# A change to a kernel

A Trainium2 kernel in raw Bass. Each change is traced through the code before it is run; then its result is given, and at the end why.

## The inputs

The reference program's inputs, by name, type and shape:

~~~text
x: float32 [8, 128, 256]
ctx_1024: float32 [8, 128, 128]
L0_xattn_Wq: float32 [256, 2048]
L0_xattn_Wk: float32 [128, 2048]
L0_xattn_Wv: float32 [128, 2048]
L0_xattn_Wo: float32 [2048, 256]
L0_xattn_gq: float32 [128]
L0_xattn_gk: float32 [128]
L0_ffn_gate_W_packed: int32 [2048, 128]
L0_ffn_gate_scales: float32 [2048, 8]
L0_ffn_up_W_packed: int32 [2048, 128]
L0_ffn_up_scales: float32 [2048, 8]
L0_ffn_down_W_packed: int32 [256, 1024]
L0_ffn_down_scales: float32 [256, 64]
~~~

## The kernel

This version passes the check below. Parts that the changes do not touch are left out, as marked.

~~~python
from contextlib import ExitStack
import concourse.bass as bass
from concourse import mybir
from concourse.alu_op_type import AluOpType as ALU
ACT = mybir.ActivationFunctionType
AX_X = mybir.AxisListType.X
F32 = mybir.dt.float32
F16 = mybir.dt.float16
BF16 = mybir.dt.bfloat16
I32 = mybir.dt.int32
U16 = mybir.dt.uint16
P = 128
B, T, DIM = 8, 128, 256
CD = 128
H, D = 16, 128
INNER = H * D
MLP = 2048
BLK = 32
KD = DIM // P
HG = 4
NG = H // HG
NS = B * NG
CH = MLP // (2 * P)
HT = 512
EPS = 1e-5
S_X = 2.0 ** 8
S_W = 2.0 ** 10
S_C = 2.0 ** 7
S_M = 2.0 ** 10
S_Q = 2.0 ** 6
S_K = 2.0 ** 8
S_P = 2.0 ** 10
S_U = 2.0 ** 7
S_F = 2.0 ** 5
S_I = 2.0 ** 3
S_QQ = 2.0 ** 3
FP4_BIAS = 2.0 ** 14
def part(view, n, shape):
    names = "abcd"[:len(shape)]
    sizes = dict(zip(names, shape))
    return view[:, 0:n].rearrange(f"p ({' '.join(names)}) -> p {' '.join(names)}", **sizes)
def need(eng, sem, value):
    if value > 0:
        eng.wait_ge(sem, value)
def xattn_ffn(nc, x, ctx, ctx_t, wq, wk, wv_t, wo, gq, gk, packed, scales, out):
    with ExitStack() as stack:
        def sb(name, shape, dt):
            return stack.enter_context(nc.sbuf_tensor(name, shape, dt))
        def sem(name):
            return stack.enter_context(nc.semaphore(name))
        bank = [stack.enter_context(nc.psum_tensor(f"bank{i}", [P, 512], F32)) for i in range(8)]
# ... lines 52 to 55 left out
        wq_lo = sb("wq_lo", [P, KD, INNER], F16)
        wk_hi = sb("wk_hi", [P, INNER], F16)
        wk_lo = sb("wk_lo", [P, INNER], F16)
        ct_hi = sb("ct_hi", [P, B * T], F16)
        ct_lo = sb("ct_lo", [P, B * T], F16)
        cx_hi = sb("cx_hi", [P, B * CD], F16)
        cx_lo = sb("cx_lo", [P, B * CD], F16)
        m_hi = sb("m_hi", [P, H, DIM], F16)
        m_lo = sb("m_lo", [P, H, DIM], F16)
        ident = sb("ident", [P, P], F32)
        ones = sb("ones", [P, 1], F16)
        ones_b = sb("ones_b", [P, 1], BF16)
        zeros = sb("zeros", [P, P], F16)
        mhalf = sb("mhalf", [P, B], F32)
        gains = sb("gains", [P, 3], F32)
        NF = CH * 3 * DIM
        stage = sb("stage", [P, 2 * NF], F32)
        wq_f = part(stage[:, 0:4096], 4096, (KD, INNER))
        wk_f = stage[:, 4096:6144]
        wv_f = stage[:, 6144:8192]
        wo_f = stage[:, 8192:12288]
        codes = stage[:, 0:NF].bitcast(I32)
        scale_f = stage[:, NF:2 * NF]
        ffn = sb("ffn", [P, 4 * NF], F16)
        wf_hi = ffn[:, 0:2 * NF]
        wf_lo = ffn[:, 2 * NF:4 * NF]
        xn1 = ffn[:, 0:4096].bitcast(F32)
        ct_f = ffn[:, 4096:6144].bitcast(F32)
        cx_f = ffn[:, 6144:8192].bitcast(F32)
        q_ring = sb("q_ring", [P, 2, 2, 512], F16)
        k_ring = sb("k_ring", [P, 2, 2, 512], F16)
        u_ring = sb("u_ring", [P, 2, 2, 512], F16)
        pt_ring = sb("pt_ring", [P, 2, 2, 512], F16)
        q_sq = sb("q_sq", [P, 512], F32)
        q_sq_lo = sb("q_sq_lo", [P, 512], F16)
        k_sq = sb("k_sq", [P, HG, T], F32)
        kn = sb("kn", [P, 2, 512], F32)
        prob = sb("prob", [P, 2, 512], F32)
        pn = sb("pn", [P, 2, 512], F32)
        kms = sb("kms", [P, 4, HG], F32)
        kss = sb("kss", [P, 4, HG], F32)
        k_rstd = sb("k_rstd", [P, 4, HG], F32)
        qms = sb("qms", [P, 4, HG], F32)
        q_rstd = sb("q_rstd", [P, 4, HG], F32)
        neg_top = sb("neg_top", [P, 4, HG], F32)
        den = sb("den", [P, 4, HG], F32)
        rden = sb("rden", [P, 4, HG], F32)
        stats = sb("stats", [P, B, 6], F32)
        mean_var = sb("mean_var", [P, B, 2], F32)
        var_eps = sb("var_eps", [P, B], F32)
        rstd = sb("rstd", [P, B], F32)
        ln2_raw = sb("ln2_raw", [P, 6], F32)
        ln2_small = sb("ln2_small", [P, 4], F32)
        xn2 = sb("xn2", [P, DIM], F32)
        CW = 3 * DIM
        code16 = sb("code16", [P, CW], U16)
        sign16 = sb("sign16", [P, CW], U16)
        sc_hi = sb("sc_hi", [P, CW], BF16)
        sc_lo = sb("sc_lo", [P, CW], F16)
        q_sq_hi = q_sq[:, :].bitcast(BF16).rearrange("p (n two) -> p n two", two=2)[:, :, 1]
        def code_chunk(c):
            return codes[:, c * CW:c * CW + CW].bitcast(U16)
        x_in = [sem(f"x_in{i}") for i in range(2)]
        W_NAMES = ("ct_a", "wk0", "wq0", "wk1", "wq1", "wk2", "wq2", "wk3", "wq3", "cx_a", "ct_b", "cx_b",
                   "wv", "wo0", "wo1")
        w_in = {n: sem(f"{n}_in") for n in W_NAMES}
        gains_in, codes_in, scales_in = sem("gains_in"), sem("codes_in"), sem("scales_in")
        out_done = sem("out_done")
        const_done, gain_done = sem("const_done"), sem("gain_done")
        dve_self = sem("dve_self")
        pool_self = sem("pool_self")
        w_hi = sem("w_hi")
        lo_done = {n: sem(f"{n}_lo_done") for n in W_NAMES[:-3]}
        ln_var, ln_rstd, ln_norm = sem("ln_var"), sem("ln_rstd"), sem("ln_norm")
        ln_turned, ln_hi, ln_lo = sem("ln_turned"), sem("ln_hi"), sem("ln_lo")
        m_prod, m_hi_done, m_lo_done = sem("m_prod"), sem("m_hi_done"), sem("m_lo_done")
        k_proj, k_turned, q_proj, q_sumsq = sem("k_proj"), sem("k_turned"), sem("q_proj"), sem("q_sumsq")
        scores, p_turned, mixed, out_proj = sem("scores"), sem("p_turned"), sem("mixed"), sem("out_proj")
        k_squared, kt_hi, q_squared = sem("k_squared"), sem("kt_hi"), sem("q_squared")
        exps, pt_hi = sem("exps"), sem("pt_hi")
        k_summed, k_meansq, k_normed, kt_lo = sem("k_summed"), sem("k_meansq"), sem("k_normed"), sem("kt_lo")
        q_meansq, q_lo, topped, neg_topped = sem("q_meansq"), sem("q_lo"), sem("topped"), sem("neg_topped")
        q_sq_split = sem("q_sq_split")
        rden_done, pt_lo, u_hi, u_lo = sem("rden_done"), sem("pt_lo"), sem("u_hi"), sem("u_lo")
        residual = sem("residual")
        k_rstd_done, q_rstd_done, p_normed = sem("k_rstd_done"), sem("q_rstd_done"), sem("p_normed")
        coded, signed, joined = sem("coded"), sem("signed"), sem("joined")
        sc_hi_done, sc_lo_done = sem("sc_hi_done"), sem("sc_lo_done")
        hi_decoded, decoded = sem("hi_decoded"), sem("decoded")
        ln2_stats, ln2_mean, ln2_var, ln2_rstd = (sem(f"ln2_{n}") for n in ("stats", "mean", "var", "rstd"))
        ln2_norm, ln2_turned, ln2_hi, ln2_lo = (sem(f"ln2_{n}") for n in ("norm", "turned", "hi", "lo"))
        gate_up, gelued, hidden, h_hi, h_lo = (sem(n) for n in ("gate_up", "gelued", "hidden", "h_hi", "h_lo"))
        down, summed, y_done = sem("down"), sem("summed"), sem("y_done")
        def head_piece(w, g):
            return w[..., 512 * g:512 * g + 512]
        splits = [("ct_a", ct_f[:, 0:2 * T], ct_hi[:, 0:2 * T], ct_lo[:, 0:2 * T], S_C)]
        for g in range(NG):
            splits.append((f"wk{g}", head_piece(wk_f, g), head_piece(wk_hi, g), head_piece(wk_lo, g), S_W))
            splits.append((f"wq{g}", head_piece(wq_f, g), head_piece(wq_hi, g), head_piece(wq_lo, g), S_W))
        splits += [("cx_a", cx_f[:, 0:2 * CD], cx_hi[:, 0:2 * CD], cx_lo[:, 0:2 * CD], S_C),
                   ("ct_b", ct_f[:, 2 * T:], ct_hi[:, 2 * T:], ct_lo[:, 2 * T:], S_C),
                   ("cx_b", cx_f[:, 2 * CD:], cx_hi[:, 2 * CD:], cx_lo[:, 2 * CD:], S_C)]
        order = {piece[0]: n for n, piece in enumerate(splits)}
        GPSIMD_LOWS = ("wq2", "wq3")
        MG = H // 2
        FIRST, LAST = -3, NS + 4
        def valid(t):
            return 0 <= t < NS
        def batch_end(t):
            return 0 <= t < NS - NG and t % NG == NG - 1
        def heads(view):
            return view.rearrange("p (h n) -> p h n", h=HG)
        S_BANK, T_BANK, U_BANK, K_BANK, Q_BANK, O_BANK, R_BANK = (bank[0], bank[1]), *bank[2:8]
        M_BANK = (O_BANK, U_BANK)
        def top(t):
            return R_BANK[:, 8 + HG * (t % 2):8 + HG * (t % 2) + HG]
        LN_PARTS = [(0, 2), (2, 4), (4, 6), (6, 8)]
        def turn_view(s):
            b = S_BANK[(s - 1) % 2] if s < NS else R_BANK
            return b[:, 0:256].rearrange("p (k t) -> p k t", k=KD)
        def ln_view(n):
            if n == 0:
                return U_BANK[:, :].rearrange("p (k t) -> p k t", k=KD), slice(0, 2 * T)
            return turn_view(n + 1), slice(T * (n + 1), T * (n + 2))
        def ln2_view(b):
            return turn_view(NG * b + 10)
        def ln_slot(s):
            return s - 1 if 2 <= s < B else None
        TILES = [(c0 + dc, half, i) for c0 in range(0, CH, 2) for half in range(2) for dc in range(2)
                 for i in range(2)]
        NU = len(TILES)
        GATE, UP = (4, 5), (0, 1)
        SUM = (2, 3, 7, 6)
        def sum_tile(half, t):
            return bank[SUM[2 * half + t // 2]][:, DIM * (t % 2):DIM * (t % 2) + DIM]
        def first_tile(half):
            return next(u for u, x in enumerate(TILES) if x[1] == half)
        def last_tile(half):
            return max(u for u, x in enumerate(TILES) if x[1] == half)
        def slot_part(s):
            for c, base in ((0, 8), (1, 19), (2, 30)):
                if base <= s < base + 6:
                    return c, s - base
            return None
        def slot_weights(s):
            for c, base in ((0, 11), (1, 23)):
                if base <= s < base + 12:
                    return c, (s - base) // 2, (s - base) % 2
            return None
        PART_TILE = {3: 2, 4: 8, 5: 11, 6: 16, 7: 19}
        def tile_parts(u):
            for c, base in PART_TILE.items():
                if base <= u < base + 3:
                    return [(c, 2 * (u - base)), (c, 2 * (u - base) + 1)]
            return []
        block = stack.enter_context(nc.Block())
        @block.sync
        def _(sp):
            x_v = x.rearrange("(b t) n -> t b n", t=T)
            wo_v = wo.rearrange("(h d) n -> d h n", d=D)
            wq_v = wq.rearrange("(k p) n -> p k n", p=P)
            def load(name, dst, src):
                sp.dma_start(dst, src).then_inc(w_in[name], 16)
            def load_wk(g):
                load(f"wk{g}", head_piece(wk_f, g), head_piece(wk, g))
            def load_wq(g):
                load(f"wq{g}", head_piece(wq_f, g), head_piece(wq_v, g))
            def load_wo(i):
                load(f"wo{i}", part(wo_f[:, 2048 * i:2048 * i + 2048], 2048, (8, DIM)),
                     wo_v[:, 8 * i:8 * i + 8, :])
            load("ct_a", ct_f[:, 0:2 * T], ctx_t[:, 0:2 * T])
            load_wk(0)
            load_wq(0)
            load_wk(1)
            load_wq(1)
            load_wk(2)
            load("wv", wv_f, wv_t)
            load_wo(0)
            load_wq(2)
            load_wk(3)
            load_wq(3)
            sp.dma_start(x_sb[:, 2:B, :], x_v[:, 2:B, :]).then_inc(x_in[1], 16)
            cx_v = ctx.rearrange("(b t) c -> t b c", t=T)
            load("cx_a", part(cx_f, 2 * CD, (2, CD)), cx_v[:, 0:2, :])
            load_wo(1)
            load("ct_b", ct_f[:, 2 * T:], ctx_t[:, 2 * T:])
            load("cx_b", part(cx_f[:, 2 * CD:], (B - 2) * CD, (B - 2, CD)), cx_v[:, 2:B, :])
            for g in range(NG):
                sp.wait_ge(lo_done[f"wk{g}"], 1)
                sp.wait_ge(lo_done[f"wq{g}"], 1)
            sp.dma_start(codes, packed).then_inc(codes_in, 16)
            sp.wait_ge(m_prod, MG)
            for i in range(8):
                sp.dma_start(scale_f[16 * i:16 * i + 16, :],
                             scales[i:i + 1, :].broadcast_to([16, NF])).then_inc(scales_in, 16)
            out_v = out.rearrange("(b t) n -> t b n", t=T)
            for b in range(B):
                sp.wait_ge(y_done, b + 1)
                sp.dma_start(out_v[:, b, :], x_sb[:, b, :]).then_inc(out_done, 16)
            sp.wait_ge(out_done, 16 * B)
        @block.gpsimd
        def _(pool):
            nc.gpsimd.memset(ident[:, :], 0.0).then_inc(pool_self, 1)
            nc.gpsimd.memset(mhalf[:, :], -0.5).then_inc(pool_self, 1)
            nc.gpsimd.memset(ones[:, :], 1.0).then_inc(pool_self, 1)
            nc.gpsimd.memset(ones_b[:, :], 1.0).then_inc(pool_self, 1)
            nc.gpsimd.memset(zeros[:, :], 0.0).then_inc(pool_self, 1)
            pool.wait_ge(pool_self, 5)
            nc.gpsimd.affine_select(out=ident[:, :], in_=ident[:, :], compare_op=ALU.not_equal, fill=1.0,
                                    base=0, pattern=[[-1, P]], channel_multiplier=1).then_inc(const_done, 1)
            def ln_root(n):
                pool.wait_ge(ln_var, n + 1)
                a, b = LN_PARTS[n]
                nc.gpsimd.tensor_tensor(rstd[:, a:b], var_eps[:, a:b], mhalf[:, a:b], ALU.pow).then_inc(ln_rstd, 1)
            def ln_norm_tile(t):
                pool.wait_ge(ln_rstd, t // 2 + 1)
                nc.gpsimd.tensor_scalar(xn1[:, DIM * t:DIM * t + DIM], x_sb[:, t, :], mean_var[:, t, 0:1],
                                        rstd[:, t:t + 1], ALU.subtract, ALU.mult).then_inc(ln_norm, 1)
            def low(piece):
                name, src, hi, lo, _ = splits[order[piece]]
                pool.wait_ge(w_hi, order[piece] + 1)
                nc.gpsimd.tensor_tensor(lo, src, hi, ALU.subtract).then_inc(lo_done[name], 1)
            def normalise_weights(t):
                pool.wait_ge(rden_done, t + 1)
                need(pool, p_turned, t - 1)
                nc.gpsimd.tensor_tensor(
                    heads(pn[:, t % 2, :]), heads(prob[:, t % 2, :]),
                    rden[:, t % 4, :].unsqueeze(2).broadcast_to([P, HG, T]), ALU.mult).then_inc(p_normed, 1)
            def square_low(t):
                pool.wait_ge(q_squared, t + 1)
                need(pool, q_sumsq, t)
                nc.gpsimd.tensor_tensor(q_sq_lo[:, :], q_sq[:, :], q_sq_hi, ALU.subtract).then_inc(q_sq_split, 1)
            def key_root(t):
                pool.wait_ge(k_meansq, t + 1)
                nc.gpsimd.tensor_tensor(k_rstd[:, t % 4, :], kms[:, t % 4, :], mhalf[:, 0:HG],
                                        ALU.pow).then_inc(k_rstd_done, 1)
            def query_root(t):
                pool.wait_ge(q_meansq, t + 1)
                nc.gpsimd.tensor_tensor(q_rstd[:, t % 4, :], qms[:, t % 4, :], mhalf[:, 0:HG],
                                        ALU.pow).then_inc(q_rstd_done, 1)
            def ln2_root(b):
                pool.wait_ge(ln2_var, b + 1)
                nc.gpsimd.tensor_tensor(ln2_small[:, 3:4], ln2_small[:, 2:3], mhalf[:, 0:1],
                                        ALU.pow).then_inc(ln2_rstd, 1)
            def ln2_norm_tile(b):
                pool.wait_ge(ln2_rstd, b + 1)
                need(pool, ln2_turned, b)
                nc.gpsimd.tensor_scalar(xn2[:, :], x_sb[:, b, :], ln2_small[:, 0:1], ln2_small[:, 3:4],
                                        ALU.subtract, ALU.mult).then_inc(ln2_norm, 1)
            def weights(c, n, a=0, b=DIM):
                w, sc = ((wf_hi, sc_hi), (wf_lo, sc_lo))[n // 3]
                if n == 0 and a == 0:
                    if c == 0:
                        pool.wait_ge(ln_turned, B - 1)
                    pool.wait_ge(joined, 2 * c + 2)
                    pool.wait_ge(sc_hi_done, c + 1)
                if n == 3 and a == 0:
                    pool.wait_ge(sc_lo_done, c + 1)
                k = slice(DIM * (n % 3) + a, DIM * (n % 3) + b)
                mags = code_chunk(c).bitcast(F16).rearrange("p (two n) -> p two n", two=2)
                dst = w[:, c * 2 * CW:c * 2 * CW + 2 * CW].rearrange("p (two n) -> p two n", two=2)
                ins = nc.gpsimd.tensor_tensor(dst[:, :, k], mags[:, :, k],
                                              sc[:, k].unsqueeze(1).broadcast_to([P, 2, b - a]), ALU.mult)
                if n == 2 and b == DIM:
                    ins.then_inc(hi_decoded, 1)
                if n == 5 and b == DIM:
                    ins.then_inc(decoded, 1)
            ln_root(0)
            for s in range(FIRST, LAST):
                if valid(s - 1):
# ... lines 326 to 354 left out
        def _(act):
# ... lines 356 to 358 left out
            def split(piece):
                name, src, hi, lo, scale = splits[order[piece]]
                act.wait_ge(w_in[name], 16)
                ins = nc.scalar.activation(hi, src, ACT.Copy, scale=scale)
                if name in GPSIMD_LOWS:
                    ins = nc.scalar.activation(src, src, ACT.Copy, scale=scale)
                ins.then_inc(w_hi, 1)
            def ln_high(n):
                act.wait_ge(ln_turned, n + 1)
                src, t = ln_view(n)
                nc.scalar.activation(xt_hi[:, :, t], src, ACT.Copy, scale=S_X).then_inc(ln_hi, 1)
            def m_high(i):
                act.wait_ge(m_prod, i + 1)
                nc.scalar.activation(m_hi[:, 2 * i:2 * i + 2, :],
                                     M_BANK[i % 2][:, :].rearrange("p (h n) -> p h n", h=2),
                                     ACT.Copy, scale=S_M).then_inc(m_hi_done, 1)
            def weights_high(t):
                act.wait_ge(p_turned, t + 1)
                need(act, mixed, t - 1)
                nc.scalar.activation(pt_ring[:, t % 2, 0, :], T_BANK[:, :], ACT.Copy, scale=S_P).then_inc(pt_hi, 1)
            def mix_high(t):
                act.wait_ge(mixed, t + 1)
                need(act, out_proj, t - 1)
                nc.scalar.activation(u_ring[:, t % 2, 0, :], U_BANK[:, :], ACT.Copy,
                                     scale=S_U / (S_C * S_P)).then_inc(u_hi, 1)
            def exponentials(t):
                act.wait_ge(neg_topped, t + 1)
                need(act, p_normed, t - 1)
                for i in range(HG):
                    h = slice(T * i, T * i + T)
                    ins = nc.scalar.activation(prob[:, t % 2, h], S_BANK[t % 2][:, h], ACT.Exp,
                                               scale=q_rstd[:, t % 4, i:i + 1], bias=neg_top[:, t % 4, i:i + 1],
                                               accum_out=den[:, t % 4, i:i + 1])
                ins.then_inc(exps, 1)
            def keys_high(t):
                act.wait_ge(k_turned, t + 1)
                need(act, scores, t - 1)
                nc.scalar.activation(k_ring[:, t % 2, 0, :], T_BANK[:, :], ACT.Copy, scale=S_K).then_inc(kt_hi, 1)
            def square_keys(t):
                act.wait_ge(k_proj, t + 1)
                need(act, k_summed, t)
                nc.scalar.activation(k_sq[:, :, :].rearrange("p h d -> p (h d)"), K_BANK[:, :],
                                     ACT.Square, scale=1.0 / (S_W * S_C)).then_inc(k_squared, 1)
            def queries_high(t):
                act.wait_ge(q_proj, t + 1)
                need(act, scores, t - 1)
                nc.scalar.activation(q_ring[:, t % 2, 0, :], Q_BANK[:, :], ACT.Copy,
                                     scale=gains[:, 2:3])
            def square_queries(t):
                act.wait_ge(q_proj, t + 1)
                need(act, q_sumsq, t)
                nc.scalar.activation(q_sq[:, :], Q_BANK[:, :], ACT.Square,
                                     scale=S_QQ / (S_W * S_X)).then_inc(q_squared, 1)
            def ln2_high(b):
                act.wait_ge(ln2_turned, b + 1)
                nc.scalar.activation(xt_hi[:, :, T * b:T * b + T], ln2_view(b), ACT.Copy,
                                     scale=S_X).then_inc(ln2_hi, 1)
            def scales_high(c):
                if c == 0:
                    act.wait_ge(scales_in, 16 * 8)
                need(act, hi_decoded, c)
                need(act, sc_lo_done, c)
                nc.scalar.activation(sc_hi[:, :], scale_f[:, c * CW:c * CW + CW], ACT.Copy,
                                     scale=S_F * FP4_BIAS).then_inc(sc_hi_done, 1)
            def gelu(u):
                act.wait_ge(gate_up, u + 1)
                if u < 2:
                    act.wait_ge(p_normed, NS - 1 + u)
                else:
                    act.wait_ge(hidden, u - 1)
                nc.scalar.activation(prob[:, u % 2, :], bank[GATE[u % 2]][:, :], ACT.Gelu_apprx_tanh,
                                     scale=1.0 / (S_F * S_X)).then_inc(gelued, 1)
            def hidden_high(u):
                act.wait_ge(hidden, u + 1)
                if u < 2:
                    act.wait_ge(mixed, NS - 1 + u)
                else:
                    act.wait_ge(down, u - 1)
                nc.scalar.activation(pt_ring[:, u % 2, 0, :], bank[UP[u % 2]][:, :], ACT.Copy).then_inc(h_hi, 1)
            for piece in ("ct_a", "wk0", "wq0", "wk1"):
                split(piece)
# ... lines 440 to 496 left out
        def _(dve):
            link_n = [0]
            def link(ins):
                link_n[0] += 1
                ins.then_inc(dve_self, 1)
                dve.wait_ge(dve_self, link_n[0])
            def ln_stats(n):
                a, b = LN_PARTS[n]
                dve.wait_ge(x_in[min(n, 1)], 16)
                for i in range(a, b):
                    ins = nc.vector.bn_stats(stats[:, i, :], x_sb[:, i, :])
                link(ins)
                for i in range(a, b):
                    ins = nc.vector.bn_aggr(mean_var[:, i, :], stats[:, i, :])
                link(ins)
                nc.vector.tensor_scalar(var_eps[:, a:b], mean_var[:, a:b, 1], EPS, None, ALU.add).then_inc(ln_var, 1)
            def ln_norm_tile(t):
                dve.wait_ge(ln_rstd, 1)
                nc.vector.tensor_scalar(xn1[:, DIM * t:DIM * t + DIM], x_sb[:, t, :], mean_var[:, t, 0:1],
                                        rstd[:, t:t + 1], ALU.subtract, ALU.mult).then_inc(ln_norm, 1)
            def ln_low(n):
                dve.wait_ge(ln_hi, n + 1)
                src, t = ln_view(n)
                nc.vector.scalar_tensor_tensor(out=xt_lo[:, :, t], in0=src, scalar=S_X, in1=xt_hi[:, :, t],
                                               op0=ALU.mult, op1=ALU.subtract).then_inc(ln_lo, 1)
            def split(piece):
                name, src, hi, lo, scale = splits[order[piece]]
                dve.wait_ge(w_hi, order[piece] + 1)
                nc.vector.scalar_tensor_tensor(out=lo, in0=src, scalar=scale, in1=hi, op0=ALU.mult,
                                               op1=ALU.subtract).then_inc(lo_done[name], 1)
            def m_low(i):
                dve.wait_ge(m_hi_done, i + 1)
                nc.vector.scalar_tensor_tensor(
                    out=m_lo[:, 2 * i:2 * i + 2, :], in0=M_BANK[i % 2][:, :].rearrange("p (h n) -> p h n", h=2),
                    scalar=S_M, in1=m_hi[:, 2 * i:2 * i + 2, :], op0=ALU.mult,
                    op1=ALU.subtract).then_inc(m_lo_done, 1)
            q_c2 = (float(D) ** -0.5 / (S_Q * S_K)) ** 2
            k_c2 = (1.0 / (S_W * S_C)) ** 2
            def normalise_keys(t):
                dve.wait_ge(k_rstd_done, t + 1)
                need(dve, k_turned, t - 1)
                nc.vector.tensor_tensor(heads(kn[:, t % 2, :]), heads(K_BANK[:, :]),
                                        k_rstd[:, t % 4, :].unsqueeze(2).broadcast_to([P, HG, D]),
                                        ALU.mult).then_inc(k_normed, 1)
            def row_tops(t):
                dve.wait_ge(scores, t + 1)
                dve.wait_ge(q_sumsq, t + 1)
                nc.vector.reduce_max(top(t), heads(S_BANK[t % 2][:, :]), AX_X).then_inc(topped, 1)
            def negate_tops(t):
                dve.wait_ge(topped, t + 1)
                dve.wait_ge(q_rstd_done, t + 1)
                nc.vector.scalar_tensor_tensor(out=neg_top[:, t % 4, :], in0=top(t), scalar=-1.0,
                                               in1=q_rstd[:, t % 4, :], op0=ALU.mult,
                                               op1=ALU.mult).then_inc(neg_topped, 1)
            def row_sums(t):
                dve.wait_ge(exps, t + 1)
                nc.vector.reciprocal(rden[:, t % 4, :], den[:, t % 4, :]).then_inc(rden_done, 1)
            def weights_low(t):
                dve.wait_ge(pt_hi, t + 1)
                nc.vector.scalar_tensor_tensor(out=pt_ring[:, t % 2, 1, :], in0=T_BANK[:, :], scalar=S_P,
                                               in1=pt_ring[:, t % 2, 0, :], op0=ALU.mult,
                                               op1=ALU.subtract).then_inc(pt_lo, 1)
            def queries_low(t):
                dve.wait_ge(q_squared, t + 1)
                nc.vector.scalar_tensor_tensor(out=q_ring[:, t % 2, 1, :], in0=Q_BANK[:, :], scalar=gains[:, 2:3],
                                               in1=q_ring[:, t % 2, 0, :], op0=ALU.mult,
                                               op1=ALU.subtract).then_inc(q_lo, 1)
            def sum_keys(t):
                dve.wait_ge(k_squared, t + 1)
                nc.vector.reduce_sum(kss[:, t % 4, :], k_sq[:, :, :], AX_X).then_inc(k_summed, 1)
            def key_means(t):
                dve.wait_ge(k_summed, t + 1)
                nc.vector.tensor_scalar(kms[:, t % 4, :], kss[:, t % 4, :], 1.0 / (D * k_c2), EPS / k_c2,
                                        ALU.mult, ALU.add).then_inc(k_meansq, 1)
            def keys_low(t):
                dve.wait_ge(kt_hi, t + 1)
                nc.vector.scalar_tensor_tensor(out=k_ring[:, t % 2, 1, :], in0=T_BANK[:, :], scalar=S_K,
                                               in1=k_ring[:, t % 2, 0, :], op0=ALU.mult,
                                               op1=ALU.subtract).then_inc(kt_lo, 1)
            def mix_low(t):
                dve.wait_ge(u_hi, t + 1)
                nc.vector.scalar_tensor_tensor(out=u_ring[:, t % 2, 1, :], in0=U_BANK[:, :],
                                               scalar=S_U / (S_C * S_P), in1=u_ring[:, t % 2, 0, :],
                                               op0=ALU.mult, op1=ALU.subtract).then_inc(u_lo, 1)
            def query_means(t):
                dve.wait_ge(q_sumsq, t + 1)
                nc.vector.tensor_scalar(qms[:, t % 4, :], R_BANK[:, 0:HG], 1.0 / (D * q_c2 * S_QQ * S_QQ),
                                        EPS / q_c2, ALU.mult, ALU.add).then_inc(q_meansq, 1)
            def add_attention(b):
                dve.wait_ge(out_proj, NG * b + NG)
                nc.vector.scalar_tensor_tensor(out=x_sb[:, b, :], in0=O_BANK[:, 0:DIM], scalar=1.0 / (S_M * S_U),
                                               in1=x_sb[:, b, :], op0=ALU.mult, op1=ALU.add).then_inc(residual, 1)
            def ln2_moments(b):
                dve.wait_ge(residual, b + 1)
                nc.vector.bn_stats(ln2_raw[:, :], x_sb[:, b, :]).then_inc(ln2_stats, 1)
            def ln2_variance(b):
                dve.wait_ge(ln2_stats, b + 1)
                need(dve, ln2_norm, b)
                nc.vector.bn_aggr(ln2_small[:, 0:2], ln2_raw[:, :]).then_inc(ln2_mean, 1)
                dve.wait_ge(ln2_mean, b + 1)
                nc.vector.tensor_scalar(ln2_small[:, 2:3], ln2_small[:, 1:2], EPS, None,
                                        ALU.add).then_inc(ln2_var, 1)
            def ln2_low(b):
                dve.wait_ge(ln2_hi, b + 1)
                cols = slice(T * b, T * b + T)
                nc.vector.scalar_tensor_tensor(out=xt_lo[:, :, cols], in0=ln2_view(b), scalar=S_X,
                                               in1=xt_hi[:, :, cols], op0=ALU.mult,
                                               op1=ALU.subtract).then_inc(ln2_lo, 1)
            def signs(c, n):
                need(dve, joined, 2 * c + n)
                mask, up = ((0x08, 12), (0x80, 8))[n]
                nc.vector.tensor_scalar(sign16[:, :], code16[:, :], mask, up, ALU.bitwise_and,
                                        ALU.logical_shift_left)
            def magnitude(c, n):
                mask, up = ((0x07, 9), (0x70, 5))[n]
                nc.vector.tensor_scalar(code_chunk(c)[:, CW * n:CW * n + CW], code16[:, :], mask, up,
                                        ALU.bitwise_and, ALU.logical_shift_left).then_inc(signed, 1)
            def join(c, n):
                dve.wait_ge(signed, 2 * c + n + 1)
                dst = code_chunk(c)[:, CW * n:CW * n + CW]
                nc.vector.tensor_tensor(dst, dst, sign16[:, :], ALU.bitwise_or).then_inc(joined, 1)
            def decode(c, n):
# ... lines 619 to 629 left out
                else:
                    dve.wait_ge(sc_hi_done, c + 1)
                    need(dve, decoded, c)
                    nc.vector.scalar_tensor_tensor(out=sc_lo[:, :], in0=scale_f[:, c * CW:c * CW + CW],
                                                   scalar=S_F * FP4_BIAS, in1=sc_hi[:, :], op0=ALU.mult,
                                                   op1=ALU.subtract).then_inc(sc_lo_done, 1)
            def hide(u):
                dve.wait_ge(gelued, u + 1)
                up = bank[UP[u % 2]]
                nc.vector.scalar_tensor_tensor(out=up[:, :], in0=up[:, :], scalar=S_I / (S_F * S_X),
                                               in1=prob[:, u % 2, :], op0=ALU.mult,
                                               op1=ALU.mult).then_inc(hidden, 1)
            def hidden_low(u):
                dve.wait_ge(h_hi, u + 1)
                nc.vector.tensor_tensor(pt_ring[:, u % 2, 1, :], bank[UP[u % 2]][:, :], pt_ring[:, u % 2, 0, :],
                                        ALU.subtract).then_inc(h_lo, 1)
            def finish(half):
                for t in range(4):
                    dve.wait_ge(summed, 2 * half + t // 2 + 1)
                    b = 4 * half + t
                    nc.vector.scalar_tensor_tensor(out=x_sb[:, b, :], in0=sum_tile(half, t),
                                                   scalar=1.0 / (S_F * S_I), in1=x_sb[:, b, :],
                                                   op0=ALU.mult, op1=ALU.add).then_inc(y_done, 1)
            ln_stats(0)
            split("ct_a")
            ln_norm_tile(0)
            ln_norm_tile(1)
            split("wk0")
            split("wq0")
            dve.wait_ge(gains_in, 32)
            nc.vector.scalar_tensor_tensor(out=gains[:, 2:3], in0=gains[:, 0:1], scalar=S_Q / (S_W * S_X),
                                           in1=gains[:, 1:2], op0=ALU.mult, op1=ALU.mult).then_inc(gain_done, 1)
            for s in range(FIRST, LAST):
                if batch_end(s - 5):
                    add_attention((s - 5) // NG)
                if valid(s + 2):
                    normalise_keys(s + 2)
                if valid(s - 2):
                    weights_low(s - 2)
                if valid(s):
                    row_tops(s)
                if valid(s + 1):
                    queries_low(s + 1)
                if valid(s):
                    negate_tops(s)
                if valid(s + 3):
                    sum_keys(s + 3)
                if batch_end(s - 6):
                    ln2_variance((s - 6) // NG)
                if valid(s + 3):
                    key_means(s + 3)
                if ln_slot(s):
                    ln_low(ln_slot(s))
                if batch_end(s - 7):
                    ln2_low((s - 7) // NG)
                if valid(s + 2):
                    keys_low(s + 2)
                part_s = slot_part(s)
                if part_s:
                    decode(*part_s)
                if valid(s - 3):
                    mix_low(s - 3)
                if batch_end(s - 5):
                    ln2_moments((s - 5) // NG)
                if valid(s):
                    row_sums(s)
                if valid(s + 1):
                    query_means(s + 1)
                if s == -3:
                    ln_low(0)
                    split("wk1")
                if s == -2:
                    split("wq1")
                    m_low(0)
                    m_low(1)
                    split("wk2")
                    ln_stats(1)
                if s == -1:
                    split("wk3")
                    m_low(2)
                    m_low(3)
                if s == 0:
                    m_low(4)
                    m_low(5)
                    split("cx_a")
                if s == 1:
                    m_low(6)
                    m_low(7)
                if s in (2, 4):
                    ln_stats(s // 2 + 1)
                if s == 3:
                    split("ct_b")
                if s == 5:
                    split("cx_b")
                if s == NS + 1:
                    hide(0)
                    hidden_low(0)
                if s == NS + 2:
                    hide(1)
                    hidden_low(1)
            add_attention(B - 1)
# ... lines 731 to 746 left out
        def _(pe):
            def three(dst, a, b, first=True, last=True):
                (a_hi, a_lo), (b_hi, b_lo) = a, b
                nc.tensor.matmul(dst, a_hi, b_hi, start=first, stop=False)
                nc.tensor.matmul(dst, a_hi, b_lo, start=False, stop=False)
                return nc.tensor.matmul(dst, a_lo, b_hi, start=False, stop=last)
            def ln_turn(n):
                dst, t = ln_view(n)
                tiles = range(t.start // T, t.stop // T)
                pe.wait_ge(ln_norm, tiles[-1] + 1)
                if n:
                    pe.wait_ge(exps, n + 1)
                for k in range(KD):
                    for j, b in enumerate(tiles):
                        ins = nc.tensor.transpose(dst[:, k, T * j:T * j + T],
                                                  xn1[:, DIM * b + P * k:DIM * b + P * k + P], ident[:, :])
                ins.then_inc(ln_turned, 1)
            def m_product(i):
                if i >= 2:
                    pe.wait_ge(m_lo_done, i - 1)
                pe.wait_ge(w_in["wv"], 16)
                pe.wait_ge(w_in["wo0" if i < 4 else "wo1"], 16)
                for t in range(2):
                    h = 2 * i + t
                    ins = nc.tensor.matmul(M_BANK[i % 2][:, DIM * t:DIM * t + DIM],
                                           wv_f[:, CD * h:CD * h + CD], wo_f[:, DIM * h:DIM * h + DIM],
                                           start=True, stop=True)
                ins.then_inc(m_prod, 1)
            def ln2_turn(b):
                pe.wait_ge(ln2_norm, b + 1)
                need(pe, ln2_lo, b)
                if b < B - 2:
                    pe.wait_ge(exps, NG * b + 10)
                else:
                    pe.wait_ge(neg_topped, NS)
                for k in range(KD):
                    ins = nc.tensor.transpose(ln2_view(b)[:, k, :],
                                              xn2[:, :].rearrange("p (f two) -> p two f", two=2)[:, k, :],
                                              ident[:, :])
                ins.then_inc(ln2_turned, 1)
            def turn_weights(t):
                pe.wait_ge(p_normed, t + 1)
                if valid(t + 3):
                    pe.wait_ge(kt_lo, t + 4)
                else:
                    pe.wait_ge(kt_lo, NS)
                    pe.wait_ge(pt_lo, t)
                for i in range(HG):
                    h = slice(T * i, T * i + T)
                    ins = nc.tensor.transpose(T_BANK[:, h], pn[:, t % 2, h], ident[:, :])
                ins.then_inc(p_turned, 1)
            def turn_keys(t):
                pe.wait_ge(k_normed, t + 1)
                need(pe, kt_lo, t)
                need(pe, pt_lo, t - 3)
                for i in range(HG):
                    h = slice(T * i, T * i + T)
                    ins = nc.tensor.transpose(T_BANK[:, h], kn[:, t % 2, h], ident[:, :])
                ins.then_inc(k_turned, 1)
            def score(t):
                pe.wait_ge(q_lo, t + 1)
                pe.wait_ge(kt_lo, t + 1)
                need(pe, exps, t - 1)
                if ln_slot(t - 1):
                    pe.wait_ge(ln_lo, ln_slot(t - 1) + 1)
                if batch_end(t - 8):
                    pe.wait_ge(ln2_lo, (t - 8) // NG + 1)
                r = t % 2
                for i in range(HG):
                    h = slice(T * i, T * i + T)
                    ins = three(S_BANK[r][:, h], (q_ring[:, r, 0, h], q_ring[:, r, 1, h]),
                                (k_ring[:, r, 0, h], k_ring[:, r, 1, h]))
                ins.then_inc(scores, 1)
            def mix(t):
                pe.wait_ge(pt_lo, t + 1)
                need(pe, u_lo, t)
                if t == 0:
                    pe.wait_ge(lo_done["cx_a"], 1)
                    pe.wait_ge(m_lo_done, MG)
                if t == 2 * NG:
                    pe.wait_ge(lo_done["cx_b"], 1)
                c = slice(CD * (t // NG), CD * (t // NG) + CD)
                three(U_BANK[:, :], (cx_hi[:, c], cx_lo[:, c]),
                      (pt_ring[:, t % 2, 0, :], pt_ring[:, t % 2, 1, :])).then_inc(mixed, 1)
            def project_keys(t):
                need(pe, k_normed, t)
                need(pe, k_squared, t)
                b, g = t // NG, t % NG
                if t < NG:
                    pe.wait_ge(lo_done[f"wk{g}"], 1)
                if t in (0, 2 * NG):
                    pe.wait_ge(lo_done["ct_b" if t else "ct_a"], 1)
                c, w = slice(T * b, T * b + T), slice(512 * g, 512 * g + 512)
                three(K_BANK[:, :], (ct_hi[:, c], ct_lo[:, c]), (wk_hi[:, w], wk_lo[:, w])).then_inc(k_proj, 1)
            def project_out(t):
                pe.wait_ge(u_lo, t + 1)
# ... lines 843 to 845 left out
                if g == 0:
                    need(pe, residual, b)
                for i in range(HG):
                    h = slice(T * i, T * i + T)
                    ins = three(O_BANK[:, 0:DIM], (u_ring[:, t % 2, 0, h], u_ring[:, t % 2, 1, h]),
                                (m_hi[:, HG * g + i, :], m_lo[:, HG * g + i, :]),
                                g == 0 and i == 0, g == NG - 1 and i == HG - 1)
                ins.then_inc(out_proj, 1)
            def project_queries(t):
# ... lines 855 to 861 left out
                c = slice(T * b, T * b + T)
                for i in range(HG):
                    w = slice(D * (HG * g + i), D * (HG * g + i) + D)
                    for k in range(KD):
                        ins = three(Q_BANK[:, T * i:T * i + T], (wq_hi[:, k, w], wq_lo[:, k, w]),
                                    (xt_hi[:, k, c], xt_lo[:, k, c]), k == 0, k == KD - 1)
                ins.then_inc(q_proj, 1)
            def sum_queries(t):
                pe.wait_ge(q_sq_split, t + 1)
                need(pe, q_meansq, t)
                need(pe, neg_topped, t)
                for i in range(HG):
                    h = slice(T * i, T * i + T)
                    nc.tensor.matmul(R_BANK[:, i:i + 1], q_sq_hi[:, h], ones_b[:, :], start=True, stop=False)
                    ins = nc.tensor.matmul(R_BANK[:, i:i + 1], q_sq_lo[:, h], ones[:, :], start=False, stop=True)
                ins.then_inc(q_sumsq, 1)
            def gates_and_ups(u):
                c, half, i = TILES[u]
                if u == 0:
                    pe.wait_ge(ln2_lo, B // 2)
                    pe.wait_ge(k_normed, NS)
                    pe.wait_ge(exps, NS - 1)
                elif u == 1:
                    pe.wait_ge(q_lo, NS)
                    pe.wait_ge(q_squared, NS)
                    pe.wait_ge(exps, NS)
                else:
                    pe.wait_ge(gelued, u - 1)
# ... lines 890 to 964 left out
def kernel(**inputs):
# ... lines 966 to 969 left out
    def columns(w):
        return w.T.reshape(w.shape[1], CH, P, 2).transpose(0, 1, 3, 2).reshape(w.shape[1], CH, 2 * P)
# ... lines 972 to 991 left out
    args = [nc.dram_tensor(n, v.shape, mybir.dt.from_np(v.dtype), kind="ExternalInput").ap()
            for n, v in arrays.items()]
    out = nc.dram_tensor("out", (B * T, DIM), F32, kind="ExternalOutput").ap()
# ... lines 995 to 998 left out
~~~

## The check

Each version is built for the chip and then run in the instruction-level simulator with its race detector on. The run must end, and the outputs must be finite and agree with the reference within bounds. A version can fail by a data race, a semaphore race, a deadlock, NaN or inf, wrong values, a read of memory that it has not written, or a refusal by the build. The simulator fills memory that was never written with NaN and refuses most reads of bytes that still belong to an earlier tile.

## Change 1, to the kernel above

~~~diff
--- before.py
+++ after.py
@@ -88,7 +88,7 @@
         pt_ring = sb("pt_ring", [P, 2, 2, 512], F16)
         q_sq = sb("q_sq", [P, 512], F32)
         q_sq_lo = sb("q_sq_lo", [P, 512], F16)
-        k_sq = sb("k_sq", [P, HG, T], F32)
+        k_sq = sb("k_sq", [P, HG, T + 1], F32)
         kn = sb("kn", [P, 2, 512], F32)
         prob = sb("prob", [P, 2, 512], F32)
         pn = sb("pn", [P, 2, 512], F32)
@@ -124,6 +124,7 @@
         const_done, gain_done = sem("const_done"), sem("gain_done")
         dve_self = sem("dve_self")
         pool_self = sem("pool_self")
+        eps_set = sem("eps_set")
         w_hi = sem("w_hi")
         lo_done = {n: sem(f"{n}_lo_done") for n in W_NAMES[:-3]}
         ln_var, ln_rstd, ln_norm = sem("ln_var"), sem("ln_rstd"), sem("ln_norm")
@@ -258,6 +259,7 @@
             nc.gpsimd.memset(ident[:, :], 0.0).then_inc(pool_self, 1)
             nc.gpsimd.memset(mhalf[:, :], -0.5).then_inc(pool_self, 1)
             nc.gpsimd.memset(ones[:, :], 1.0).then_inc(pool_self, 1)
+            nc.gpsimd.memset(k_sq[:, :, T:T + 1], EPS).then_inc(eps_set, 1)
             nc.gpsimd.memset(ones_b[:, :], 1.0).then_inc(pool_self, 1)
             nc.gpsimd.memset(zeros[:, :], 0.0).then_inc(pool_self, 1)
             pool.wait_ge(pool_self, 5)
@@ -276,18 +278,18 @@
                 pool.wait_ge(w_hi, order[piece] + 1)
                 nc.gpsimd.tensor_tensor(lo, src, hi, ALU.subtract).then_inc(lo_done[name], 1)
             def normalise_weights(t):
-                pool.wait_ge(rden_done, t + 1)
+                pool.wait_ge(exps, t + 1)
                 need(pool, p_turned, t - 1)
                 nc.gpsimd.tensor_tensor(
                     heads(pn[:, t % 2, :]), heads(prob[:, t % 2, :]),
-                    rden[:, t % 4, :].unsqueeze(2).broadcast_to([P, HG, T]), ALU.mult).then_inc(p_normed, 1)
+                    den[:, t % 4, :].unsqueeze(2).broadcast_to([P, HG, T]), ALU.divide).then_inc(p_normed, 1)
             def square_low(t):
                 pool.wait_ge(q_squared, t + 1)
                 need(pool, q_sumsq, t)
                 nc.gpsimd.tensor_tensor(q_sq_lo[:, :], q_sq[:, :], q_sq_hi, ALU.subtract).then_inc(q_sq_split, 1)
             def key_root(t):
-                pool.wait_ge(k_meansq, t + 1)
-                nc.gpsimd.tensor_tensor(k_rstd[:, t % 4, :], kms[:, t % 4, :], mhalf[:, 0:HG],
+                pool.wait_ge(k_summed, t + 1)
+                nc.gpsimd.tensor_tensor(k_rstd[:, t % 4, :], kss[:, t % 4, :], mhalf[:, 0:HG],
                                         ALU.pow).then_inc(k_rstd_done, 1)
             def query_root(t):
                 pool.wait_ge(q_meansq, t + 1)
@@ -393,12 +395,13 @@
             def keys_high(t):
                 act.wait_ge(k_turned, t + 1)
                 need(act, scores, t - 1)
-                nc.scalar.activation(k_ring[:, t % 2, 0, :], T_BANK[:, :], ACT.Copy, scale=S_K).then_inc(kt_hi, 1)
+                nc.scalar.activation(k_ring[:, t % 2, 0, :], T_BANK[:, :], ACT.Copy,
+                                     scale=S_K / (S_W * S_C)).then_inc(kt_hi, 1)
             def square_keys(t):
                 act.wait_ge(k_proj, t + 1)
                 need(act, k_summed, t)
-                nc.scalar.activation(k_sq[:, :, :].rearrange("p h d -> p (h d)"), K_BANK[:, :],
-                                     ACT.Square, scale=1.0 / (S_W * S_C)).then_inc(k_squared, 1)
+                nc.scalar.activation(k_sq[:, :, 0:T], heads(K_BANK[:, :]),
+                                     ACT.Square, scale=float(D) ** -0.5 / (S_W * S_C)).then_inc(k_squared, 1)
             def queries_high(t):
                 act.wait_ge(q_proj, t + 1)
                 need(act, scores, t - 1)
@@ -531,7 +534,6 @@
                     scalar=S_M, in1=m_hi[:, 2 * i:2 * i + 2, :], op0=ALU.mult,
                     op1=ALU.subtract).then_inc(m_lo_done, 1)
             q_c2 = (float(D) ** -0.5 / (S_Q * S_K)) ** 2
-            k_c2 = (1.0 / (S_W * S_C)) ** 2
             def normalise_keys(t):
                 dve.wait_ge(k_rstd_done, t + 1)
                 need(dve, k_turned, t - 1)
@@ -548,9 +550,6 @@
                 nc.vector.scalar_tensor_tensor(out=neg_top[:, t % 4, :], in0=top(t), scalar=-1.0,
                                                in1=q_rstd[:, t % 4, :], op0=ALU.mult,
                                                op1=ALU.mult).then_inc(neg_topped, 1)
-            def row_sums(t):
-                dve.wait_ge(exps, t + 1)
-                nc.vector.reciprocal(rden[:, t % 4, :], den[:, t % 4, :]).then_inc(rden_done, 1)
             def weights_low(t):
                 dve.wait_ge(pt_hi, t + 1)
                 nc.vector.scalar_tensor_tensor(out=pt_ring[:, t % 2, 1, :], in0=T_BANK[:, :], scalar=S_P,
@@ -563,14 +562,13 @@
                                                op1=ALU.subtract).then_inc(q_lo, 1)
             def sum_keys(t):
                 dve.wait_ge(k_squared, t + 1)
+                if t == 0:
+                    dve.wait_ge(eps_set, 1)
                 nc.vector.reduce_sum(kss[:, t % 4, :], k_sq[:, :, :], AX_X).then_inc(k_summed, 1)
-            def key_means(t):
-                dve.wait_ge(k_summed, t + 1)
-                nc.vector.tensor_scalar(kms[:, t % 4, :], kss[:, t % 4, :], 1.0 / (D * k_c2), EPS / k_c2,
-                                        ALU.mult, ALU.add).then_inc(k_meansq, 1)
             def keys_low(t):
                 dve.wait_ge(kt_hi, t + 1)
-                nc.vector.scalar_tensor_tensor(out=k_ring[:, t % 2, 1, :], in0=T_BANK[:, :], scalar=S_K,
+                nc.vector.scalar_tensor_tensor(out=k_ring[:, t % 2, 1, :], in0=T_BANK[:, :],
+                                               scalar=S_K / (S_W * S_C),
                                                in1=k_ring[:, t % 2, 0, :], op0=ALU.mult,
                                                op1=ALU.subtract).then_inc(kt_lo, 1)
             def mix_low(t):
@@ -676,8 +674,6 @@
                     sum_keys(s + 3)
                 if batch_end(s - 6):
                     ln2_variance((s - 6) // NG)
-                if valid(s + 3):
-                    key_means(s + 3)
                 if ln_slot(s):
                     ln_low(ln_slot(s))
                 if batch_end(s - 7):
@@ -691,8 +687,6 @@
                     mix_low(s - 3)
                 if batch_end(s - 5):
                     ln2_moments((s - 5) // NG)
-                if valid(s):
-                    row_sums(s)
                 if valid(s + 1):
                     query_means(s + 1)
                 if s == -3:
~~~

### Trace

1. The hunks, in order.
- `k_sq` grows from `[P, HG, T]` to `[P, HG, T + 1]`, fp32.
- A new semaphore `eps_set` appears.
- A Pool memset writes `k_sq[:, :, T:T + 1]` with EPS and increments `eps_set`.
- `normalise_weights` waits on `exps` and divides by `den`, where it waited on `rden_done` and multiplied by `rden`.
- `key_root` waits on `k_summed` and reads `kss`, where it waited on `k_meansq` and read `kms`.
- `keys_high` and `keys_low` use the scale `S_K / (S_W * S_C)` on T_BANK.
- `square_keys` writes only columns 0:T, scaled by D^-0.5/(S_W*S_C).
- `k_c2`, `row_sums` and `key_means` go, with their calls. `sum_keys(0)` gains a wait on `eps_set`.

2. Key arithmetic. K_BANK holds 2^17 times the true key. Before, `kss` was sum(k²) of the true key. `kms` multiplied it by 2^34/128 and added EPS·2^34, so `k_rstd` was 2^-17 times the true root and `kn` was the true normalised key. Now each square is k²/128. Summing 128 of them plus the EPS cell gives mean(k²)+EPS, so `k_rstd` is the true root and `kn` is 2^17 too large. T_BANK carries that factor, and the high and low parts both multiply by S_K/2^17. `k_ring` receives 2^8 times the normalised key, as before. All extra factors are powers of two in fp32, so the fp16 range is unchanged. `S_K` inside `q_c2` still matches.

3. Is EPS added exactly once per head? `reduce_sum(kss[:, t % 4, :], k_sq[:, :, :], AX_X)` reduces 129 columns for each of 4 heads, giving `[P, 4]`. Column 128 is written only by the memset, and `k_sq[:, :, 0:T]` never touches it in any of the 32 trips. Once is correct.

4. First read of the pad. `sum_keys(0)` runs at s=-3 and waits `eps_set >= 1`, which the memset raises on completion. Later trips on the same queue follow that wait. The memset is not counted in `pool_self`. That semaphore still gets five increments (ident, mhalf, ones, ones_b, zeros) against `wait_ge(pool_self, 5)`. The ACT write at t=0 and the memset touch disjoint bytes: 0:512 against 512:516 of each 516-byte head row. ACT's output steps 129 elements per head, all along the same partition, and its input `heads(K_BANK)` is `[P,4,128]` too. Shapes agree.

5. Reuse of `k_sq`. `square_keys(t)` waits `need(act, k_summed, t)`, so the reduction t-1 has finished. For t=1 that is value 1; for t=31 it is value 31. Closed by that line.

6. `kss` now crosses to Pool. Slot t%4 is rewritten by `sum_keys(t+4)`. Can `key_root(t)` still be reading? `sum_keys(4)` is issued in s=1, while `normalise_keys(0)` in s=-2 waited `k_rstd_done >= 1`, which `key_root(0)` raises. For t=27 the same holds: `normalise_keys(27)` at s=25, `sum_keys(31)` at s=28. `k_rstd` slot t%4 is rewritten by `key_root(t+4)`, which needs `k_summed` t+5. That needs `k_proj` t+5, and `project_keys(t+4)` needs `k_normed` t+4, so the read by `normalise_keys(t)` is over.

7. `den` now crosses to Pool. `exponentials(t)` increments `exps` on the fourth activation. ScalarE's queue is strict FIFO, so the three before it are covered; the previous DVE reader depended on the same increment. Slot 0 is rewritten by `exponentials(4)`, which waits `p_normed >= 3`, beyond `normalise_weights(0)`. `prob` slot t%2 is guarded for t+2 by `p_normed >= t+1`. `pn` still waits on `p_turned`. `gelu(0)` waits `p_normed` 31 and `gelu(1)` waits 32, so the tail remains ordered.

8. Waits removed with `row_sums`: DVE no longer waits `exps` t+1. Which DVE writes need it? `neg_top` slot 0 at t=4 does: `row_tops(4)` waits `scores >= 5`, and `score(4)` waits `exps >= 3`, so `exponentials(0)` is done. `q_rstd` slot 0 is rewritten by Pool after `q_meansq >= 5`. That follows `sum_queries(4)`, which waits `neg_topped >= 4`; `negate_tops(3)` follows `scores >= 4`, hence `exps >= 2`. Both read sides are over. `hide(0)` writes bank 0 only after `gelued`, and `gates_and_ups(0)` waited `exps >= NS - 1`.

9. Waits removed with `key_means`: DVE no longer waits on its own `k_summed`. Did anything later in the slot rest on it? `negate_tops` has `topped`. `keys_low` has `kt_hi`. `ln2_variance` has `ln2_stats`, and its second half has `ln2_mean`. `ln_stats` uses `link`. `queries_low(0)` reads `gains[:, 2:3]` written by DVE: `normalise_keys(0)` waits `k_rstd_done`, which follows `k_summed` 1 from an instruction after the gain product. That also gives the completion fact by way of Pool. The visible signs and join code has `signed` and `joined`; the rest of `decode` is left out.

10. T_BANK. Does `turn_weights(t)` overwrite before `weights_low(t-1)` reads? It waits `kt_lo` t+4; that follows `k_turned` t+4, and `turn_keys(t+3)` waits `pt_lo` t. Ordered without the removed wait.

11. Pool formerly learned DVE progress through `rden_done`. The overlay of `ffn` by `weights` needs the `ct_f` and `cx_f` reads finished. Those splits end at s=5, and `joined >= 2` comes from DVE work at s=8 or later. `xn1` is guarded by `ln_turned`. Not dependent on the removed edge.

12. Could the new waits close a cycle? Each replacement waits for an event that already preceded the old one, and `eps_set` is raised at the head of the Pool queue with no wait before it. No cycle can form from these.

13. Operands. Pool reads and writes SBUF only: `prob`, `den`, `pn`, `kss`, `k_rstd`, `k_sq`. Divide on Pool has both inputs and its output in fp32. The Trainium skill does not list which ALU ops this engine's tensor_tensor takes; `pow` is already used there, so divide is a small residual build risk. `den` is at least about 1, since the row maximum is subtracted, so no division by zero. The growth is 16 bytes per partition. `kms`, `rden`, `rden_done` and `k_meansq` are left unused in the printed code. Left-out lines in the Pool loop, `decode`, `project_queries` and elsewhere are not guessed at.

14. Weighing. No fault was found. The riskiest new access is DVE's read of the EPS column, closed by `dve.wait_ge(eps_set, 1)`. Next is Pool's direct read of `den`, closed by `exps` forward and by `p_normed` on reuse. The scales cancel by exact powers of two. The forecast is a pass, with divide on Pool and the unseen lines as the remaining doubt.

Verdict before the run: it passes the check (chance of passing: 88 in 100).

### Result

The version was refused by the build.

~~~text
AssertionError: tensor_tensor on nc.gpsimd: divide with in0 dt.float32, in1 dt.float32 and out dt.float32 has no Pool-engine datapath: with a floating-point out the Pool engine runs only pow, or add, subtract and mult on floating-point inputs (neuron-cc: NCC_IBIR766 "the Pool engine only supports pow/add/subtract/mult for float TensorTensor", or NCC_IXCG966 / NCC_IXCG083 when in0 is a 32- or 64-bit integer); use nc.vector.tensor_tensor
  line 989, in kernel: xattn_ffn(nc, *args, out)
  line 257, in xattn_ffn: @block.gpsimd
  line 328, in _: normalise_weights(s - 1)
  line 283, in normalise_weights: nc.gpsimd.tensor_tensor(
~~~

## Trying a fix

The message names `normalise_weights`, reached from `normalise_weights(s - 1)`. The change turned its `tensor_tensor` from `ALU.mult` by `rden` into `ALU.divide` by `den`. `prob`, `den` and `pn` are all float32. With a floating-point output, Pool's `tensor_tensor` runs only pow, add, subtract and mult, so the build refuses divide. Step 13 named this risk but left it open. No other printed Pool instruction divides. A repair must supply 1/`den` through allowed operations while keeping `row_sums` off the Vector engine. Pool can raise `den` to the power -1 into `rden`, wait for that write, and multiply as before. Restoring `reciprocal` on Vector would undo that part of the change. The exponent needs a float32 tile of -1, with its own semaphore so that the count of `pool_self` stays five.

~~~diff
--- before.py
+++ after.py
@@ -68,4 +68,5 @@
         zeros = sb("zeros", [P, P], F16)
         mhalf = sb("mhalf", [P, B], F32)
+        minus_one = sb("minus_one", [P, HG], F32)
         gains = sb("gains", [P, 3], F32)
         NF = CH * 3 * DIM
@@ -126,4 +127,5 @@
         pool_self = sem("pool_self")
         eps_set = sem("eps_set")
+        minus_one_set = sem("minus_one_set")
         w_hi = sem("w_hi")
         lo_done = {n: sem(f"{n}_lo_done") for n in W_NAMES[:-3]}
@@ -259,4 +261,5 @@
             nc.gpsimd.memset(ident[:, :], 0.0).then_inc(pool_self, 1)
             nc.gpsimd.memset(mhalf[:, :], -0.5).then_inc(pool_self, 1)
+            nc.gpsimd.memset(minus_one[:, :], -1.0).then_inc(minus_one_set, 1)
             nc.gpsimd.memset(ones[:, :], 1.0).then_inc(pool_self, 1)
             nc.gpsimd.memset(k_sq[:, :, T:T + 1], EPS).then_inc(eps_set, 1)
@@ -264,4 +267,5 @@
             nc.gpsimd.memset(zeros[:, :], 0.0).then_inc(pool_self, 1)
             pool.wait_ge(pool_self, 5)
+            pool.wait_ge(minus_one_set, 1)
             nc.gpsimd.affine_select(out=ident[:, :], in_=ident[:, :], compare_op=ALU.not_equal, fill=1.0,
                                     base=0, pattern=[[-1, P]], channel_multiplier=1).then_inc(const_done, 1)
@@ -280,8 +284,11 @@
             def normalise_weights(t):
                 pool.wait_ge(exps, t + 1)
+                nc.gpsimd.tensor_tensor(rden[:, t % 4, :], den[:, t % 4, :], minus_one[:, :],
+                                        ALU.pow).then_inc(rden_done, 1)
                 need(pool, p_turned, t - 1)
+                pool.wait_ge(rden_done, t + 1)
                 nc.gpsimd.tensor_tensor(
                     heads(pn[:, t % 2, :]), heads(prob[:, t % 2, :]),
-                    den[:, t % 4, :].unsqueeze(2).broadcast_to([P, HG, T]), ALU.divide).then_inc(p_normed, 1)
+                    rden[:, t % 4, :].unsqueeze(2).broadcast_to([P, HG, T]), ALU.mult).then_inc(p_normed, 1)
             def square_low(t):
                 pool.wait_ge(q_squared, t + 1)
~~~

Both float32 operations, pow and mult, are on the message's list. `rden_done` counts one per call and orders the multiply after the power. `rden` slot t%4 is rewritten only after `exps` t+5, which follows `p_normed` t+3, so the old read is over. The new tile holds 16 bytes per partition before padding. What remains is a fault the build hid, such as an ordering in left-out lines that relied on `row_sums` or `key_means`. A pass is likely. Chance of passing: 85 in 100.

The patched version passed the check.

The run confirms that the build accepts both operations and that the check passes; the patched version was not run on a chip. The patch cures the fault for the check, with no more order than the new reads of `minus_one` and `rden` need. It keeps `row_sums` off the Vector queue, and gives up the single Pool division for a power, a wait and a multiply, plus one constant tile. No other printed Pool operation needs mending.

## Why change 1 failed

The deciding rule comes from the build: an ALU op is legal on Pool for an instruction and its dtypes, and float division in `tensor_tensor` is outside the set. No schedule, semaphore or value plays a part. Before the change these lines kept to the set, because the division was a `reciprocal` on the Vector queue and Pool only multiplied by `rden`.

On a chip. The build refuses this version, so no program exists and nothing reaches a chip.

The trace in hindsight. Step 13 reached the place and let it go: "`pow` is already used there, so divide is a small residual build risk." The presence of `pow` was taken as evidence for divide, though one accepted op says nothing about another. The step checked the fp32 dtypes and the SBUF placement, but it never settled the op itself.

The printed code gave a warning. Every unchanged `nc.gpsimd.tensor_tensor` in the printed lines uses subtract, mult or pow, and the kernel before the change took the reciprocal on `nc.vector` before multiplying on Pool. Divide was the only ALU op new to that engine in the change, which made it the riskiest edit. Step 14 instead ranked the read of the EPS column as riskiest. The patched version leaves that read and its wait as they were, and passes.

Steps 2 and 14 speak only of powers of two, but the factor `float(D) ** -0.5` in `square_keys` is 2^-3.5, which fp32 rounds. The effect is of fp32 rounding size and had no part in the refusal. The deciding counts hold on a recount: 2^17 and 2^34 in step 2, five `pool_self` increments in step 4, and the slot reuse of `kss`, `den` and `neg_top` in steps 6 to 8.

To carry over. When a change gives a Pool `tensor_tensor` with floating-point output a new ALU op, check that op against pow and, on floating-point inputs, add, subtract and mult before tracing any semaphores. Another op already accepted on that engine does not vouch for it.
